# A change to a kernel

A Trainium2 kernel in raw Bass. Each change is traced through the code before it is run; then its result is given, and at the end why.

## The inputs

From the reference program:

~~~python
kernel_name = 'mk_dlrm_tower_d1_rec_r8_8f5d8a'
~~~

The reference program's inputs, by name, type and shape:

~~~text
dense_ctx: float32 [512, 16]
ids: int32 [512, 40]
tbl_0: float32 [1000, 64]
tbl_1: float32 [1250, 64]
tbl_2: float32 [1250, 64]
tbl_3: float32 [1250, 64]
tbl_4: float32 [125000, 64]
tbl_5: float32 [1000, 64]
tbl_6: float32 [125000, 64]
tbl_7: float32 [125000, 64]
tbl_8: float32 [1000, 64]
tbl_9: float32 [1250, 64]
tbl_10: float32 [1000, 64]
tbl_11: float32 [1000, 64]
tbl_12: float32 [1000, 64]
tbl_13: float32 [1250, 64]
tbl_14: float32 [1250, 64]
tbl_15: float32 [12500, 64]
tbl_16: float32 [1250, 64]
tbl_17: float32 [12500, 64]
tbl_18: float32 [12500, 64]
tbl_19: float32 [1000, 64]
tbl_20: float32 [1000, 64]
tbl_21: float32 [12500, 64]
tbl_22: float32 [1250, 64]
tbl_23: float32 [1000, 64]
tbl_24: float32 [1250, 64]
tbl_25: float32 [1000, 64]
tbl_26: float32 [12500, 64]
tbl_27: float32 [1000, 64]
tbl_28: float32 [1250, 64]
tbl_29: float32 [12500, 64]
tbl_30: float32 [12500, 64]
tbl_31: float32 [1250, 64]
tbl_32: float32 [1250, 64]
tbl_33: float32 [1000, 64]
tbl_34: float32 [1000, 64]
tbl_35: float32 [1000, 64]
tbl_36: float32 [1250, 64]
tbl_37: float32 [1250, 64]
tbl_38: float32 [1000, 64]
tbl_39: float32 [1250, 64]
W_top1: float32 [796, 512]
b_top1: float32 [512]
W_top2: float32 [512, 256]
b_top2: float32 [256]
W_top3: float32 [256, 1]
L0_rec_param: float32 [64, 780, 64]
~~~

## The kernel

This version passes the check below.

~~~python
from contextlib import ExitStack
import concourse.bass as bass
from concourse import mybir
P = 128
BATCH = 512
TABLES = 40
EMB = 64
DENSE = 16
HID1 = 512
HID2 = 256
BLOCKS = TABLES // 2
ROWBLKS = BATCH // P
QUAD = 32
F32 = mybir.dt.float32
F32R = mybir.dt.float32r
I32 = mybir.dt.int32
ALU = mybir.AluOpType
ACT = mybir.ActivationFunctionType
def plan_steps():
    steps, ends = [], []
    for m in range(BLOCKS):
        steps += [("cross", m, j) for j in range(m)] if m > 1 else [("cross", 0, 1)] * m
        if m % 2:
            steps.append(("diag", m - 1, m))
        ends.append(len(steps))
    return steps, ends
def tile_pairs():
    tiles = []
    for kind, m, j in plan_steps()[0]:
        if kind == "cross":
            tiles += [((2 * j, c), (2 * j + 1, c)) for c in (2 * m, 2 * m + 1)]
        else:
            tiles += [((2 * k, 2 * k + 1), None) for k in (m, j)]
    return tiles
def table_order(rows_of):
    first = [c for c, n in enumerate(rows_of) if n == LOOKUP_ROWS][:2 * len(LOOKED_UP)]
    assert len(first) == 2 * len(LOOKED_UP)
    others = [c for c in range(len(rows_of)) if c not in first]
    return [(first if place // 2 in LOOKED_UP else others).pop(0) for place in range(len(rows_of))]
STEPS, BLOCK_END = plan_steps()
NSTEPS = len(STEPS)
CHUNK = 4
CHUNKS = NSTEPS // CHUNK
BATCH_STEPS = 4
ZTILES = 2 * P // QUAD * QUAD // 4
ZSTEPS = ZTILES // 2
ZCHUNKS = -(-NSTEPS // ZSTEPS)
DENSE_ROW = 8
def z_row(tile, odd):
    chunk, at = divmod(tile, ZTILES)
    return chunk * P + (at % 4) * QUAD + 2 * (at // 4) + odd
RAW_SLOTS = 3
W_SLOTS = 3
X_SLOTS = 3
V_SLOTS = 3
PROD_SLOTS = 8
LOOKED_UP = (0, 3)
LOOKUP_ROWS = 1000
LOOKUP_CHUNKS = 8
LOOKUP_PARTS = LOOKUP_ROWS // LOOKUP_CHUNKS
HOT_SLOTS = 4
BLOCK_LEAD = 10
RAMP_LEAD = 4
ROW_SLOTS = 4
def block_prep_at():
    at = {0: [0, 1], 1: [2], 2: [3]}
    for m in range(4, BLOCKS):
        at.setdefault(max(BLOCK_END[m - 2], BLOCK_END[m - 1] - (RAMP_LEAD if m < 9 else BLOCK_LEAD)), []).append(m)
    return at
def chunk_prep_at():
    at = {0: [0, 1]}
    for k in range(2, CHUNKS):
        at.setdefault(CHUNK * (k - 2) + 1, []).append(k)
    return at
def dlrm_tower(nc, dense_t, ids, first_ids, tables, weights, w1, b1, w2, b2, w3, ident_in, row_no_in, out):
    assert NSTEPS % CHUNK == 0 and NSTEPS % BATCH_STEPS == 0
    prep_block, prep_chunk = block_prep_at(), chunk_prep_at()
    K1 = ZCHUNKS
    K2 = HID1 // P
    K3 = HID2 // P
    mlp_parts = [(1, k) for k in range(K1)] + [(2, k) for k in range(K2)]
    split_mlp_at = {2 * NSTEPS // 3 + 5 * i: part for i, part in enumerate(mlp_parts)}
    with ExitStack() as ctx:
        def sb(name, shape, dt):
            return ctx.enter_context(nc.sbuf_tensor(name, shape, dt))
        def sem(name):
            return ctx.enter_context(nc.semaphore(name))
        ident = sb("ident", [P, P + 2 * QUAD], F32)
        selector = sb("selector", [P, 2 * QUAD], F32)
        ids_sb = sb("ids_sb", [P, ROWBLKS, TABLES], I32)
        rows = sb("rows", [P, ROW_SLOTS, ROWBLKS, 2, EMB], F32)
        x_t = sb("x_t", [P, BLOCKS, BATCH], F32)
        x_split = sb("x_split", [P, 2, 2, BATCH], F32R)
        x_dup = sb("x_dup", [P, X_SLOTS, 2, 2, BATCH], F32R)
        raw = sb("raw", [P, RAW_SLOTS, CHUNK * P], F32)
        w_high = sb("w_high", [P, 2, CHUNK * P], F32R)
        w_low = sb("w_low", [P, 2, CHUNK * P], F32R)
        w_st = sb("w_st", [P, W_SLOTS, 2, CHUNK * P], F32R)
        prod = sb("prod", [P, PROD_SLOTS, 2, BATCH], F32)
        z_high = sb("z_high", [P, K1, BATCH], F32R)
        z_low = sb("z_low", [P, K1, BATCH], F32R)
        w3_sb = sb("w3_sb", [P, K3], F32)
        b1_sb = sb("b1_sb", [P, K2], F32)
        b2_sb = sb("b2_sb", [P, K3], F32)
        dense_sb = sb("dense_sb", [DENSE, BATCH], F32)
        row_no = sb("row_no", [P, LOOKUP_CHUNKS], F32)
        w1_raw = sb("w1_raw", [P, HID1], F32)
        w1_high = sb("w1_high", [P, K1, HID1], F32R)
        w1_low = sb("w1_low", [P, K1, HID1], F32R)
        w2_raw = w1_raw[:, 0:HID2]
        w2_high = sb("w2_high", [P, K2, HID2], F32R)
        w2_low = sb("w2_low", [P, K2, HID2], F32R)
        look_ids = prod[:, 0:PROD_SLOTS:4, :, :].bitcast(I32)
        look_rows = prod[:, 1:PROD_SLOTS:4, :, :]
        one_hot = prod[:, PROD_SLOTS - HOT_SLOTS // 2:, :, :].rearrange("p a b n -> p (a b) n")
        assert BLOCK_END[LOOKED_UP[1] - 1] <= 4 and PROD_SLOTS == 8 and LOOKUP_CHUNKS * EMB == BATCH
        h1 = prod[:, 0:2, :, :].rearrange("p a b n -> p (a b) n")
        h1_high = x_dup[:, 0, :, :, :].rearrange("p a b n -> p (a b) n")
        h1_low = x_dup[:, 1, :, :, :].rearrange("p a b n -> p (a b) n")
        h2 = prod[:, 4, :, :]
        y_sb = prod[0:1, 5, 0, :]
        v_ps = ctx.enter_context(nc.psum_tensor("v_ps", [P, V_SLOTS, 2, BATCH], F32))
        z_ps = ctx.enter_context(nc.psum_tensor("z_ps", [P, BATCH], F32))
        t_ps = ctx.enter_context(nc.psum_tensor("t_ps", [P, BATCH], F32))
        h1_ps = v_ps[:, 0:2, :, :].rearrange("p a b n -> p (a b) n")
        h2_ps = v_ps[:, 2, :, :]
        y_ps = t_ps[0:1, :]
        look_ps = z_ps[:, :]
        consts_loaded = sem("consts_loaded")
        ids_loaded = sem("ids_loaded")
        row_no_loaded = sem("row_no_loaded")
        mlp_loaded = sem("mlp_loaded")
        w1_loaded = sem("w1_loaded")
        w2_loaded = sem("w2_loaded")
        look_loaded = [sem(f"look_loaded{m}") for m in LOOKED_UP]
        one_hot_done = sem("one_hot_done")
        one_hot_used = sem("one_hot_used")
        gathered = [sem(f"gathered{m}") for m in range(BLOCKS)]
        transposed = sem("transposed")
        x_copied = sem("x_copied")
        x_low_done = sem("x_low_done")
        x_own_done = sem("x_own_done")
        x_dup_moved = [sem(f"x_dup_moved{i}") for i in range(X_SLOTS)]
        raw_loaded = [sem(f"raw_loaded{i}") for i in range(RAW_SLOTS)]
        w_high_done = sem("w_high_done")
        w_st_high = sem("w_st_high")
        w_low_done = sem("w_low_done")
        w_low_moved = [sem(f"w_low_moved{i}") for i in range(W_SLOTS)]
        v_done = sem("v_done")
        prod_done = sem("prod_done")
        reduced = sem("reduced")
        z_high_done = sem("z_high_done")
        z_low_done = sem("z_low_done")
        w1_high_done = sem("w1_high_done")
        w1_low_done = sem("w1_low_done")
        w2_high_done = sem("w2_high_done")
        w2_low_done = sem("w2_low_done")
        h1_summed = sem("h1_summed")
        h1_done = sem("h1_done")
        h1_high_done = sem("h1_high_done")
        h1_low_done = sem("h1_low_done")
        h2_summed = sem("h2_summed")
        h2_done = sem("h2_done")
        y_summed = sem("y_summed")
        y_done = sem("y_done")
        y_stored = sem("y_stored")
        block = ctx.enter_context(nc.Block())
        def selector_at(tile):
            first = QUAD - 1 - 2 * (tile % ZTILES // 4)
            return selector[:, first:first + QUAD]
        @block.sync
        def _(sp):
            def load_raw(k):
                if k >= RAW_SLOTS:
                    sp.wait_ge(w_high_done, k - RAW_SLOTS + 1)
                    sp.wait_ge(w_st_high, 2 * (k - RAW_SLOTS + 1))
                    sp.wait_ge(w_low_done, k - RAW_SLOTS + 1)
                sp.dma_start(raw[:, k % RAW_SLOTS, :], weights[:, k * CHUNK * P:(k + 1) * CHUNK * P]) \
                    .then_inc(raw_loaded[k % RAW_SLOTS], 16)
            def move_low(k):
                sp.wait_ge(w_low_done, k + 1)
                if k >= W_SLOTS:
                    sp.wait_ge(v_done, CHUNK * (k - W_SLOTS + 1))
                sp.dma_start(w_st[EMB:P, k % W_SLOTS, 0, :].bitcast(F32), w_low[0:EMB, k % 2, :].bitcast(F32)) \
                    .then_inc(w_low_moved[k % W_SLOTS], 16)
                sp.dma_start(w_st[0:EMB, k % W_SLOTS, 1, :].bitcast(F32), w_low[EMB:P, k % 2, :].bitcast(F32)) \
                    .then_inc(w_low_moved[k % W_SLOTS], 16)
            def duplicate(m):
                sp.wait_ge(x_copied, 2 * (m + 1))
                sp.wait_ge(x_low_done, m + 1)
                if m >= X_SLOTS:
                    sp.wait_ge(v_done, BLOCK_END[(m - X_SLOTS) | 1])
                for table in (1, 0):
                    other = slice((1 - table) * EMB, (2 - table) * EMB)
                    sp.dma_start(x_dup[other, m % X_SLOTS, table, :, :].bitcast(F32),
                                 x_split[table * EMB:(table + 1) * EMB, m % 2, :, :].bitcast(F32)) \
                        .then_inc(x_dup_moved[m % X_SLOTS], 16)
            def load_look_up(i):
                for table in range(2):
                    sp.dma_start(look_ids[:, i, table, :],
                                 first_ids[2 * i + table:2 * i + table + 1, :].to_broadcast([P, BATCH])) \
                        .then_inc(look_loaded[i], 16)
                    sp.dma_start(look_rows[0:LOOKUP_PARTS, i, table, :],
                                 tables[2 * LOOKED_UP[i] + table].rearrange("(p k) e -> p (k e)", k=LOOKUP_CHUNKS)) \
                        .then_inc(look_loaded[i], 16)
            sp.dma_start(row_no[:, :], row_no_in).then_inc(row_no_loaded, 16)
            load_look_up(0)
            load_raw(0)
            sp.dma_start(ident[:, :], ident_in[:, 0:P + 2 * QUAD]).then_inc(consts_loaded, 16)
            load_look_up(1)
            for k in range(1, RAW_SLOTS):
                load_raw(k)
            sp.dma_start(selector[:, :], ident_in[:, P + 2 * QUAD:]).then_inc(consts_loaded, 16)
            sp.dma_start(dense_sb[:, :], dense_t).then_inc(consts_loaded, 16)
            for t in range(NSTEPS):
                for k in prep_chunk.get(t, []):
                    if RAW_SLOTS <= k + RAW_SLOTS - 1 < CHUNKS:
                        load_raw(k + RAW_SLOTS - 1)
                    move_low(k)
                for m in prep_block.get(t, []):
                    duplicate(m)
                layer, k = split_mlp_at.get(t + 4, (0, 0))
                if layer:
                    src, dst, loaded, low_done = ((w1, w1_raw, w1_loaded, w1_low_done) if layer == 1 else
                                                  (w2, w2_raw, w2_loaded, w2_low_done))
                    if k >= 1:
                        sp.wait_ge(low_done, k)
                    elif layer == 2:
                        sp.wait_ge(w1_low_done, K1)
                    sp.dma_start(dst[:, :], src[k * P:(k + 1) * P, :]).then_inc(loaded, 16)
                if t == CHUNK:
                    sp.dma_start(b1_sb[:, :], b1).then_inc(mlp_loaded, 16)
                    sp.dma_start(b2_sb[:, :], b2).then_inc(mlp_loaded, 16)
                    sp.dma_start(w3_sb[:, :], w3).then_inc(mlp_loaded, 16)
            sp.wait_ge(y_done, 1)
            sp.dma_start(out, y_sb).then_inc(y_stored, 16)
            sp.wait_ge(y_stored, 16)
        @block.gpsimd
        def _(pool):
            def split_mlp_weights(part):
                layer, k = part
                sb_raw, high, low, high_done, low_done = (
                    (w1_raw, w1_high, w1_low, w1_high_done, w1_low_done) if layer == 1 else
                    (w2_raw, w2_high, w2_low, w2_high_done, w2_low_done))
                pool.wait_ge(high_done, k + 1)
                pool.tensor_tensor(low[:, k, :], sb_raw[:, :], high[:, k, :], ALU.subtract) \
                    .then_inc(low_done, 1)
            pool.dma_start(ids_sb[:, :, :], ids.rearrange("(k p) c -> p k c", p=P)).then_inc(ids_loaded, 16)
            pool.wait_ge(ids_loaded, 16)
            for m in range(BLOCKS):
                if m in LOOKED_UP:
                    continue
                if m >= ROW_SLOTS:
                    pool.wait_ge(transposed, m - ROW_SLOTS + 1)
                for table in range(2):
                    for k in range(ROWBLKS):
                        c = 2 * m + table
                        pool.indirect_dma_start(
                            rows[:, m % ROW_SLOTS, k, table, :], None, tables[c],
                            bass.IndirectOffsetOnAxis(ap=ids_sb[:, k, c:c + 1], axis=0),
                        ).then_inc(gathered[m], 16)
            for part in mlp_parts:
                split_mlp_weights(part)
        @block.scalar
        def _(act):
            def split_chunk(k):
                act.wait_ge(raw_loaded[k % RAW_SLOTS], 16 * (k // RAW_SLOTS + 1))
                if k >= 2:
                    act.wait_ge(w_low_done, k - 1)
                nc.scalar.activation(w_high[:, k % 2, :], raw[:, k % RAW_SLOTS, :], ACT.Copy) \
                    .then_inc(w_high_done, 1)
                if k >= W_SLOTS:
                    act.wait_ge(v_done, CHUNK * (k - W_SLOTS + 1))
                for tile in range(2):
                    half = slice(tile * EMB, (tile + 1) * EMB)
                    nc.scalar.activation(w_st[half, k % W_SLOTS, tile, :], raw[half, k % RAW_SLOTS, :],
                                         ACT.Copy).then_inc(w_st_high, 1)
            def copy_block(m):
                src = look_ps if m in LOOKED_UP else t_ps[:, :]
                act.wait_ge(transposed, m + 1)
                nc.scalar.activation(x_t[:, m, :], src, ACT.Copy).then_inc(x_copied, 1)
                if m >= 2:
                    act.wait_ge(x_dup_moved[(m - 2) % X_SLOTS], 32 * ((m - 2) // X_SLOTS + 1))
                    act.wait_ge(x_low_done, m - 1)
                nc.scalar.activation(x_split[:, m % 2, 0, :], src, ACT.Copy).then_inc(x_copied, 1)
            def own_halves(m):
                if m >= X_SLOTS:
                    act.wait_ge(v_done, BLOCK_END[(m - X_SLOTS) | 1])
                for part in range(2):
                    if part == 1:
                        act.wait_ge(x_low_done, m + 1)
                    for table in (1, 0):
                        half = slice(table * EMB, (table + 1) * EMB)
                        src = (look_ps if m in LOOKED_UP else t_ps) if part == 0 else x_split[:, m % 2, 1, :]
                        nc.scalar.activation(x_dup[half, m % X_SLOTS, table, part, :], src[half, :],
                                             ACT.Copy).then_inc(x_own_done, 1)
            def z_chunk(n):
                act.wait_ge(reduced, min((n + 1) * ZSTEPS, NSTEPS) // BATCH_STEPS)
                nc.scalar.activation(z_high[:, n, :], z_ps[:, :], ACT.Copy).then_inc(z_high_done, 1)
            for t in range(NSTEPS):
                for k in prep_chunk.get(t, []):
                    split_chunk(k)
                for m in prep_block.get(t, []):
                    copy_block(m)
                    own_halves(m)
                if t >= ZSTEPS + 4 and (t - 4) % ZSTEPS == 0:
                    z_chunk((t - 4) // ZSTEPS - 1)
                layer, k = split_mlp_at.get(t, (0, 0))
                if layer == 1:
                    act.wait_ge(w1_loaded, 16 * (k + 1))
                    nc.scalar.activation(w1_high[:, k, :], w1_raw[:, :], ACT.Copy).then_inc(w1_high_done, 1)
                if layer == 2:
                    act.wait_ge(w2_loaded, 16 * (k + 1))
                    nc.scalar.activation(w2_high[:, k, :], w2_raw[:, :], ACT.Copy).then_inc(w2_high_done, 1)
            z_chunk(ZCHUNKS - 1)
            act.wait_ge(mlp_loaded, 48)
            for i in range(K2):
                act.wait_ge(h1_summed, i + 1)
                nc.scalar.activation(h1[:, i, :], h1_ps[:, i, :], ACT.Relu, bias=b1_sb[:, i:i + 1]) \
                    .then_inc(h1_done, 1)
                nc.scalar.activation(h1_high[:, i, :], h1_ps[:, i, :], ACT.Relu, bias=b1_sb[:, i:i + 1]) \
                    .then_inc(h1_high_done, 1)
            for i in range(K3):
                act.wait_ge(h2_summed, i + 1)
                nc.scalar.activation(h2[:, i, :], h2_ps[:, i, :], ACT.Relu, bias=b2_sb[:, i:i + 1]) \
                    .then_inc(h2_done, 1)
            act.wait_ge(y_summed, 1)
            nc.scalar.activation(y_sb, y_ps, ACT.Copy).then_inc(y_done, 1)
        @block.vector
        def _(dve):
            def low_chunk(k):
                dve.wait_ge(w_high_done, k + 1)
                if k >= 2:
                    dve.wait_ge(w_low_moved[(k - 2) % W_SLOTS], 32 * ((k - 2) // W_SLOTS + 1))
                nc.vector.tensor_tensor(w_low[:, k % 2, :], raw[:, k % RAW_SLOTS, :], w_high[:, k % 2, :],
                                        ALU.subtract).then_inc(w_low_done, 1)
            def low_block(m):
                dve.wait_ge(x_copied, 2 * (m + 1))
                if m >= 2:
                    dve.wait_ge(x_dup_moved[(m - 2) % X_SLOTS], 32 * ((m - 2) // X_SLOTS + 1))
                    dve.wait_ge(x_own_done, 4 * (m - 1))
                nc.vector.tensor_tensor(x_split[:, m % 2, 1, :], x_t[:, m, :], x_split[:, m % 2, 0, :],
                                        ALU.subtract).then_inc(x_low_done, 1)
            def z_chunk(n):
                dve.wait_ge(z_high_done, n + 1)
                nc.vector.tensor_tensor(z_low[:, n, :], z_ps[:, :], z_high[:, n, :], ALU.subtract) \
                    .then_inc(z_low_done, 1)
            def multiply(t):
                kind, m, j = STEPS[t]
                dve.wait_ge(v_done, t + 1)
                if t >= PROD_SLOTS:
                    dve.wait_ge(reduced, (t - PROD_SLOTS) // BATCH_STEPS + 1)
                if j > m:
                    dve.wait_ge(x_copied, 2 * j + 1)
                if kind == "cross":
                    x = x_t[:, j, :].unsqueeze(1).to_broadcast([P, 2, BATCH])
                else:
                    x = x_t[:, m:m + 2, :]
                nc.vector.tensor_tensor(prod[:, t % PROD_SLOTS, :, :], v_ps[:, t % V_SLOTS, :, :], x,
                                        ALU.mult).then_inc(prod_done, 1)
            def one_hots(i, chunks):
                dve.wait_ge(look_loaded[i], 64)
                for k in chunks:
                    for table in range(2):
                        at = 2 * k + table
                        n = 2 * i * LOOKUP_CHUNKS + at
                        if at >= HOT_SLOTS:
                            dve.wait_ge(one_hot_used, n - HOT_SLOTS + 1 - i)
                        elif i >= 1:
                            dve.wait_ge(transposed, LOOKED_UP[i - 1] + 1)
                        nc.vector.tensor_scalar(one_hot[:, n % HOT_SLOTS, :], look_ids[:, i, table, :],
                                                row_no[:, k:k + 1], None, ALU.is_equal) \
                            .then_inc(one_hot_done, 1)
            dve.wait_ge(row_no_loaded, 16)
            one_hots(0, range(LOOKUP_CHUNKS))
            for t in range(NSTEPS):
                for k in prep_chunk.get(t, []):
                    low_chunk(k)
                for m in prep_block.get(t, []):
                    if m == 1:
                        one_hots(1, range(4))
                    elif m == 2:
                        one_hots(1, range(4, 6))
                    elif m == 3:
                        one_hots(1, range(6, LOOKUP_CHUNKS))
                    low_block(m)
                if t >= ZSTEPS + 4 and (t - 4) % ZSTEPS == 0:
                    z_chunk((t - 4) // ZSTEPS - 1)
                multiply(t)
            z_chunk(ZCHUNKS - 1)
            for i in range(K2):
                dve.wait_ge(h1_done, i + 1)
                dve.wait_ge(h1_high_done, i + 1)
                nc.vector.tensor_tensor(h1_low[:, i, :], h1[:, i, :], h1_high[:, i, :], ALU.subtract) \
                    .then_inc(h1_low_done, 1)
        @block.tensor
        def _(pe):
            def look_up_block(i, chunks):
                pe.wait_ge(look_loaded[i], 64)
                if i >= 1:
                    pe.wait_ge(x_copied, 2 * (LOOKED_UP[i - 1] + 1))
                    pe.wait_ge(x_own_done, 4 * LOOKED_UP[i - 1] + 2)
                for k in chunks:
                    for table in range(2):
                        n = 2 * (i * LOOKUP_CHUNKS + k) + table
                        pe.wait_ge(one_hot_done, n + 1)
                        last = nc.tensor.matmul(
                            look_ps[table * EMB:(table + 1) * EMB, :],
                            look_rows[0:LOOKUP_PARTS, i, table, k * EMB:(k + 1) * EMB],
                            one_hot[0:LOOKUP_PARTS, n % HOT_SLOTS, :],
                            start=(k == 0), stop=(k == LOOKUP_CHUNKS - 1))
                        done = k == LOOKUP_CHUNKS - 1 and table == 1
                        last.then_inc(transposed if done else one_hot_used, 1)
            def transpose_block(m):
                if m == 1:
                    pe.wait_ge(consts_loaded, 48)
                pe.wait_ge(gathered[m], 16 * 2 * ROWBLKS)
                if m > 1:
                    before = m - 2 if m - 1 in LOOKED_UP else m - 1
                    pe.wait_ge(x_copied, 2 * (before + 1))
                    pe.wait_ge(x_own_done, 4 * before + 2)
                for k in range(ROWBLKS):
                    last = nc.tensor.transpose(
                        t_ps[:, k * P:(k + 1) * P],
                        rows[:, m % ROW_SLOTS, k, :, :].rearrange("p c e -> p (c e)"),
                        ident[:, QUAD:QUAD + P])
                last.then_inc(transposed, 1)
            def bilinear(t):
                kind, m, j = STEPS[t]
                k, at = divmod(t, CHUNK)
                if at == 0:
                    pe.wait_ge(w_st_high, 2 * (k + 1))
                    pe.wait_ge(w_low_moved[k % W_SLOTS], 32 * (k // W_SLOTS + 1))
                newest = m if kind == "cross" else j
                pe.wait_ge(x_own_done, 4 * (newest + 1))
                pe.wait_ge(x_dup_moved[newest % X_SLOTS], 32 * (newest // X_SLOTS + 1))
                if t >= V_SLOTS:
                    pe.wait_ge(prod_done, t - V_SLOTS + 1)
                for tile in range(2):
                    blk, table = (m, tile) if kind == "cross" else ((m, j)[tile], 1)
                    for part in range(2):
                        last = nc.tensor.matmul(
                            v_ps[:, t % V_SLOTS, tile, :],
                            w_st[:, k % W_SLOTS, tile, at * P:(at + 1) * P],
                            x_dup[:, blk % X_SLOTS, table, part, :],
                            start=(part == 0), stop=(part == 1))
                last.then_inc(v_done, 1)
            def reduce_batch(n):
                t0 = n * BATCH_STEPS
                chunk = t0 // ZSTEPS
                pe.wait_ge(prod_done, t0 + BATCH_STEPS)
                if t0 % ZSTEPS == 0 and chunk >= 1:
                    pe.wait_ge(z_high_done, chunk)
                    pe.wait_ge(z_low_done, chunk)
                tiles = min(ZTILES, 2 * NSTEPS - chunk * ZTILES)
                for i in range(2 * BATCH_STEPS):
                    step, tile = t0 + i // 2, 2 * t0 + i
                    quad = tile % 4
                    at = tile % ZTILES
                    dense_follows = quad == 0 and chunk == ZCHUNKS - 1
                    last = nc.tensor.matmul(z_ps[quad * QUAD:(quad + 1) * QUAD, :], selector_at(tile),
                                            prod[:, step % PROD_SLOTS, i % 2, :],
                                            start=(at < 4), stop=(at >= tiles - 4 and not dense_follows))
                if t0 == NSTEPS - BATCH_STEPS:
                    last = nc.tensor.matmul(z_ps[0:QUAD, :],
                                            ident[0:DENSE, QUAD - DENSE_ROW:2 * QUAD - DENSE_ROW],
                                            dense_sb[:, :], start=False, stop=True)
                last.then_inc(reduced, 1)
            for t in range(NSTEPS):
                for m in prep_block.get(t, []):
                    if m == LOOKED_UP[0]:
                        look_up_block(0, range(LOOKUP_CHUNKS))
                    elif m == LOOKED_UP[1]:
                        look_up_block(1, range(LOOKUP_CHUNKS // 2, LOOKUP_CHUNKS))
                    else:
                        transpose_block(m)
                    if m == 1:
                        look_up_block(1, range(LOOKUP_CHUNKS // 2))
                bilinear(t)
                if t >= V_SLOTS and (t - V_SLOTS) % BATCH_STEPS == BATCH_STEPS - 1:
                    reduce_batch((t - V_SLOTS) // BATCH_STEPS)
            for n in range((NSTEPS - 1 - V_SLOTS - BATCH_STEPS + 1) // BATCH_STEPS + 1, NSTEPS // BATCH_STEPS):
                reduce_batch(n)
            def layer(out_ps, w_hi, w_lo, in_hi, in_lo, chunks, in_ready, summed):
                for n in range(chunks):
                    if in_ready is not None:
                        in_ready(n)
                    for p, (w, x) in enumerate(((w_hi, in_hi), (w_lo, in_hi), (w_hi, in_lo))):
                        last = nc.tensor.matmul(out_ps, w(n), x(n), start=(n == 0 and p == 0),
                                                stop=(n == chunks - 1 and p == 2))
                last.then_inc(summed, 1)
            pe.wait_ge(prod_done, NSTEPS)
            pe.wait_ge(w1_high_done, K1)
            pe.wait_ge(w1_low_done, K1)
            def z_ready(n):
                pe.wait_ge(z_high_done, n + 1)
                pe.wait_ge(z_low_done, n + 1)
            def h1_ready(n):
                pe.wait_ge(h1_high_done, n + 1)
                pe.wait_ge(h1_low_done, n + 1)
            for i in range(K2):
                cols = slice(i * P, (i + 1) * P)
                layer(h1_ps[:, i, :], lambda n: w1_high[:, n, cols], lambda n: w1_low[:, n, cols],
                      lambda n: z_high[:, n, :], lambda n: z_low[:, n, :], K1, z_ready if i == 0 else None,
                      h1_summed)
            pe.wait_ge(w2_high_done, K2)
            pe.wait_ge(w2_low_done, K2)
            for i in range(K3):
                cols = slice(i * P, (i + 1) * P)
                layer(h2_ps[:, i, :], lambda n: w2_high[:, n, cols], lambda n: w2_low[:, n, cols],
                      lambda n: h1_high[:, n, :], lambda n: h1_low[:, n, :], K2, h1_ready if i == 0 else None,
                      h2_summed)
            pe.wait_ge(mlp_loaded, 48)
            pe.wait_ge(x_copied, 2 * BLOCKS)
            for n in range(K3):
                pe.wait_ge(h2_done, n + 1)
                last = nc.tensor.matmul(y_ps, w3_sb[:, n:n + 1], h2[:, n, :], start=(n == 0),
                                        stop=(n == K3 - 1))
            last.then_inc(y_summed, 1)
def kernel(**inputs):
    import numpy as np
    import concourse.bacc as bacc
    from concourse.bass_utils import run_bass_kernel_spmd
    pair_of = {}
    for r in range(TABLES - 1):
        for c in range(r + 1, TABLES):
            pair_of[(r, c)] = len(pair_of)
    tiles = tile_pairs()
    table_at = table_order([inputs[f"tbl_{c}"].shape[0] for c in range(TABLES)])
    places = {a: i for i, a in enumerate(table_at)}
    assert sorted(places) == list(range(TABLES))
    def pair(rc):
        a, b = table_at[rc[0]], table_at[rc[1]]
        return pair_of[(min(a, b), max(a, b))], a > b
    param = np.asarray(inputs["L0_rec_param"]).transpose(1, 0, 2)
    npairs = param.shape[0]
    both_ways = np.concatenate([param, param.transpose(0, 2, 1), np.zeros((1, EMB, EMB), param.dtype)])
    order = np.array([[2 * npairs if rc is None else pair(rc)[0] + npairs * pair(rc)[1] for rc in t]
                      for t in tiles])
    weights = both_ways[order.reshape(NSTEPS, 2, 2)]
    weights = np.ascontiguousarray(weights.transpose(1, 3, 0, 2, 4).reshape(P, NSTEPS * P))
    w_top1 = np.asarray(inputs["W_top1"])
    w1 = np.zeros((ZCHUNKS * P, HID1), w_top1.dtype)
    for t, pairs in enumerate(tiles):
        for odd, rc in enumerate(pairs):
            if rc is not None:
                w1[z_row(t, odd)] = w_top1[pair(rc)[0]]
    dense_at = (ZCHUNKS - 1) * P + DENSE_ROW
    w1[dense_at:dense_at + DENSE] = w_top1[npairs:]
    consts = np.zeros((P, P + 4 * QUAD), np.float32)
    consts[:, QUAD:QUAD + P] = np.eye(P, dtype=np.float32)
    consts[0:EMB, P + 2 * QUAD + QUAD - 1] = 1.0
    consts[EMB:P, P + 2 * QUAD + QUAD] = 1.0
    arrays = {
        "dense_t": np.ascontiguousarray(np.asarray(inputs["dense_ctx"]).T),
        "ids": np.ascontiguousarray(np.asarray(inputs["ids"])[:, table_at]),
        "first_ids": np.ascontiguousarray(
            np.asarray(inputs["ids"]).T[[table_at[2 * m + i] for m in LOOKED_UP for i in range(2)]]),
        "weights": weights,
        "w1": w1,
        "b1": np.ascontiguousarray(np.asarray(inputs["b_top1"]).reshape(-1, P).T),
        "w2": np.ascontiguousarray(inputs["W_top2"]),
        "b2": np.ascontiguousarray(np.asarray(inputs["b_top2"]).reshape(-1, P).T),
        "w3": np.ascontiguousarray(np.asarray(inputs["W_top3"]).reshape(-1, P).T),
        "consts": consts,
        "row_numbers": np.arange(P * LOOKUP_CHUNKS, dtype=np.float32).reshape(P, LOOKUP_CHUNKS),
    }
    for c in range(TABLES):
        arrays[f"tbl_{c}"] = np.ascontiguousarray(inputs[f"tbl_{c}"])
    nc = bacc.Bacc("TRN2", target_bir_lowering=False, num_devices=1)
    dram = {name: nc.dram_tensor(name, a.shape, mybir.dt.from_np(a.dtype), kind="ExternalInput").ap()
            for name, a in arrays.items()}
    y = nc.dram_tensor("y", (1, BATCH), F32, kind="ExternalOutput").ap()
    dlrm_tower(nc, dram["dense_t"], dram["ids"], dram["first_ids"], [dram[f"tbl_{c}"] for c in table_at],
               dram["weights"],
               dram["w1"], dram["b1"], dram["w2"], dram["b2"], dram["w3"], dram["consts"], dram["row_numbers"], y)
    result = run_bass_kernel_spmd(nc, [arrays], core_ids=[0])
    return result.results[0]["y"].reshape(BATCH, 1)
~~~

## The check

Each version is built for the chip and then run in the instruction-level simulator with its race detector on. The run must end, and the outputs must be finite and agree with the reference within bounds. A version can fail by a data race, a semaphore race, a deadlock, NaN or inf, wrong values, a read of memory that it has not written, or a refusal by the build. The simulator fills memory that was never written with NaN and refuses most reads of bytes that still belong to an earlier tile.

## Change 1, to the kernel above

~~~diff
--- before.py
+++ after.py
@@ -68,8 +68,8 @@
         at.setdefault(max(BLOCK_END[m - 2], BLOCK_END[m - 1] - (RAMP_LEAD if m < 9 else BLOCK_LEAD)), []).append(m)
     return at
 def chunk_prep_at():
-    at = {0: [0, 1]}
-    for k in range(2, CHUNKS):
+    at = {0: [0], 1: [1], 3: [2]}
+    for k in range(3, CHUNKS):
         at.setdefault(CHUNK * (k - 2) + 1, []).append(k)
     return at
 def dlrm_tower(nc, dense_t, ids, first_ids, tables, weights, w1, b1, w2, b2, w3, ident_in, row_no_in, out):
@@ -125,7 +125,7 @@
         h1_ps = v_ps[:, 0:2, :, :].rearrange("p a b n -> p (a b) n")
         h2_ps = v_ps[:, 2, :, :]
         y_ps = t_ps[0:1, :]
-        look_ps = z_ps[:, :]
+        look_ps = (v_ps[:, V_SLOTS - 1, 0, :], z_ps[:, :])
         consts_loaded = sem("consts_loaded")
         ids_loaded = sem("ids_loaded")
         row_no_loaded = sem("row_no_loaded")
@@ -137,6 +137,7 @@
         one_hot_used = sem("one_hot_used")
         gathered = [sem(f"gathered{m}") for m in range(BLOCKS)]
         transposed = sem("transposed")
+        x_high_done = sem("x_high_done")
         x_copied = sem("x_copied")
         x_low_done = sem("x_low_done")
         x_own_done = sem("x_own_done")
@@ -186,7 +187,7 @@
                 sp.dma_start(w_st[0:EMB, k % W_SLOTS, 1, :].bitcast(F32), w_low[EMB:P, k % 2, :].bitcast(F32)) \
                     .then_inc(w_low_moved[k % W_SLOTS], 16)
             def duplicate(m):
-                sp.wait_ge(x_copied, 2 * (m + 1))
+                sp.wait_ge(x_high_done, m + 1)
                 sp.wait_ge(x_low_done, m + 1)
                 if m >= X_SLOTS:
                     sp.wait_ge(v_done, BLOCK_END[(m - X_SLOTS) | 1])
@@ -212,13 +213,15 @@
                 load_raw(k)
             sp.dma_start(selector[:, :], ident_in[:, P + 2 * QUAD:]).then_inc(consts_loaded, 16)
             sp.dma_start(dense_sb[:, :], dense_t).then_inc(consts_loaded, 16)
+            move_low(0)
             for t in range(NSTEPS):
+                for m in prep_block.get(t, []):
+                    duplicate(m)
                 for k in prep_chunk.get(t, []):
                     if RAW_SLOTS <= k + RAW_SLOTS - 1 < CHUNKS:
                         load_raw(k + RAW_SLOTS - 1)
-                    move_low(k)
-                for m in prep_block.get(t, []):
-                    duplicate(m)
+                    if k > 0:
+                        move_low(k)
                 layer, k = split_mlp_at.get(t + 4, (0, 0))
                 if layer:
                     src, dst, loaded, low_done = ((w1, w1_raw, w1_loaded, w1_low_done) if layer == 1 else
@@ -275,15 +278,14 @@
                     half = slice(tile * EMB, (tile + 1) * EMB)
                     nc.scalar.activation(w_st[half, k % W_SLOTS, tile, :], raw[half, k % RAW_SLOTS, :],
                                          ACT.Copy).then_inc(w_st_high, 1)
-            def copy_block(m):
-                src = look_ps if m in LOOKED_UP else t_ps[:, :]
+            def split_block(m):
+                src = look_ps[LOOKED_UP.index(m)] if m in LOOKED_UP else t_ps[:, :]
                 act.wait_ge(transposed, m + 1)
-                nc.scalar.activation(x_t[:, m, :], src, ACT.Copy).then_inc(x_copied, 1)
                 if m >= 2:
                     act.wait_ge(x_dup_moved[(m - 2) % X_SLOTS], 32 * ((m - 2) // X_SLOTS + 1))
                     act.wait_ge(x_low_done, m - 1)
-                nc.scalar.activation(x_split[:, m % 2, 0, :], src, ACT.Copy).then_inc(x_copied, 1)
-            def own_halves(m):
+                nc.scalar.activation(x_split[:, m % 2, 0, :], src, ACT.Copy).then_inc(x_high_done, 1)
+                nc.scalar.activation(x_t[:, m, :], src, ACT.Copy).then_inc(x_copied, 1)
                 if m >= X_SLOTS:
                     act.wait_ge(v_done, BLOCK_END[(m - X_SLOTS) | 1])
                 for part in range(2):
@@ -291,18 +293,19 @@
                         act.wait_ge(x_low_done, m + 1)
                     for table in (1, 0):
                         half = slice(table * EMB, (table + 1) * EMB)
-                        src = (look_ps if m in LOOKED_UP else t_ps) if part == 0 else x_split[:, m % 2, 1, :]
-                        nc.scalar.activation(x_dup[half, m % X_SLOTS, table, part, :], src[half, :],
-                                             ACT.Copy).then_inc(x_own_done, 1)
+                        part_src = x_split[half, m % 2, 1, :] if part else src[half, :]
+                        nc.scalar.activation(x_dup[half, m % X_SLOTS, table, part, :], part_src, ACT.Copy) \
+                            .then_inc(x_own_done, 1)
             def z_chunk(n):
                 act.wait_ge(reduced, min((n + 1) * ZSTEPS, NSTEPS) // BATCH_STEPS)
                 nc.scalar.activation(z_high[:, n, :], z_ps[:, :], ACT.Copy).then_inc(z_high_done, 1)
+            split_chunk(0)
             for t in range(NSTEPS):
+                for m in prep_block.get(t, []):
+                    split_block(m)
                 for k in prep_chunk.get(t, []):
-                    split_chunk(k)
-                for m in prep_block.get(t, []):
-                    copy_block(m)
-                    own_halves(m)
+                    if k > 0:
+                        split_chunk(k)
                 if t >= ZSTEPS + 4 and (t - 4) % ZSTEPS == 0:
                     z_chunk((t - 4) // ZSTEPS - 1)
                 layer, k = split_mlp_at.get(t, (0, 0))
@@ -335,11 +338,12 @@
                 nc.vector.tensor_tensor(w_low[:, k % 2, :], raw[:, k % RAW_SLOTS, :], w_high[:, k % 2, :],
                                         ALU.subtract).then_inc(w_low_done, 1)
             def low_block(m):
-                dve.wait_ge(x_copied, 2 * (m + 1))
+                src = look_ps[LOOKED_UP.index(m)] if m in LOOKED_UP else t_ps[:, :]
+                dve.wait_ge(x_high_done, m + 1)
                 if m >= 2:
                     dve.wait_ge(x_dup_moved[(m - 2) % X_SLOTS], 32 * ((m - 2) // X_SLOTS + 1))
                     dve.wait_ge(x_own_done, 4 * (m - 1))
-                nc.vector.tensor_tensor(x_split[:, m % 2, 1, :], x_t[:, m, :], x_split[:, m % 2, 0, :],
+                nc.vector.tensor_tensor(x_split[:, m % 2, 1, :], src, x_split[:, m % 2, 0, :],
                                         ALU.subtract).then_inc(x_low_done, 1)
             def z_chunk(n):
                 dve.wait_ge(z_high_done, n + 1)
@@ -350,8 +354,7 @@
                 dve.wait_ge(v_done, t + 1)
                 if t >= PROD_SLOTS:
                     dve.wait_ge(reduced, (t - PROD_SLOTS) // BATCH_STEPS + 1)
-                if j > m:
-                    dve.wait_ge(x_copied, 2 * j + 1)
+                dve.wait_ge(x_copied, j + 1)
                 if kind == "cross":
                     x = x_t[:, j, :].unsqueeze(1).to_broadcast([P, 2, BATCH])
                 else:
@@ -372,20 +375,22 @@
                                                 row_no[:, k:k + 1], None, ALU.is_equal) \
                             .then_inc(one_hot_done, 1)
             dve.wait_ge(row_no_loaded, 16)
-            one_hots(0, range(LOOKUP_CHUNKS))
+            one_hots(0, range(5))
+            low_chunk(0)
+            one_hots(0, range(5, LOOKUP_CHUNKS))
+            one_hots(1, range(1))
             for t in range(NSTEPS):
-                for k in prep_chunk.get(t, []):
-                    low_chunk(k)
                 for m in prep_block.get(t, []):
                     if m == 1:
-                        one_hots(1, range(4))
-                    elif m == 2:
-                        one_hots(1, range(4, 6))
-                    elif m == 3:
-                        one_hots(1, range(6, LOOKUP_CHUNKS))
+                        one_hots(1, range(1, 3))
                     low_block(m)
+                for k in prep_chunk.get(t, []):
+                    if k > 0:
+                        low_chunk(k)
                 if t >= ZSTEPS + 4 and (t - 4) % ZSTEPS == 0:
                     z_chunk((t - 4) // ZSTEPS - 1)
+                if t < 2:
+                    one_hots(1, (range(3, 4), range(4, LOOKUP_CHUNKS))[t])
                 multiply(t)
             z_chunk(ZCHUNKS - 1)
             for i in range(K2):
@@ -397,15 +402,12 @@
         def _(pe):
             def look_up_block(i, chunks):
                 pe.wait_ge(look_loaded[i], 64)
-                if i >= 1:
-                    pe.wait_ge(x_copied, 2 * (LOOKED_UP[i - 1] + 1))
-                    pe.wait_ge(x_own_done, 4 * LOOKED_UP[i - 1] + 2)
                 for k in chunks:
                     for table in range(2):
                         n = 2 * (i * LOOKUP_CHUNKS + k) + table
                         pe.wait_ge(one_hot_done, n + 1)
                         last = nc.tensor.matmul(
-                            look_ps[table * EMB:(table + 1) * EMB, :],
+                            look_ps[i][table * EMB:(table + 1) * EMB, :],
                             look_rows[0:LOOKUP_PARTS, i, table, k * EMB:(k + 1) * EMB],
                             one_hot[0:LOOKUP_PARTS, n % HOT_SLOTS, :],
                             start=(k == 0), stop=(k == LOOKUP_CHUNKS - 1))
@@ -417,8 +419,8 @@
                 pe.wait_ge(gathered[m], 16 * 2 * ROWBLKS)
                 if m > 1:
                     before = m - 2 if m - 1 in LOOKED_UP else m - 1
-                    pe.wait_ge(x_copied, 2 * (before + 1))
                     pe.wait_ge(x_own_done, 4 * before + 2)
+                    pe.wait_ge(x_low_done, before + 1)
                 for k in range(ROWBLKS):
                     last = nc.tensor.transpose(
                         t_ps[:, k * P:(k + 1) * P],
@@ -511,7 +513,8 @@
                       lambda n: h1_high[:, n, :], lambda n: h1_low[:, n, :], K2, h1_ready if i == 0 else None,
                       h2_summed)
             pe.wait_ge(mlp_loaded, 48)
-            pe.wait_ge(x_copied, 2 * BLOCKS)
+            pe.wait_ge(x_own_done, 4 * BLOCKS)
+            pe.wait_ge(x_low_done, BLOCKS)
             for n in range(K3):
                 pe.wait_ge(h2_done, n + 1)
                 last = nc.tensor.matmul(y_ps, w3_sb[:, n:n + 1], h2[:, n, :], start=(n == 0),
~~~

### Trace

1. Hunks in order.
 - `chunk_prep_at`: chunk 1 moves to t=1 and chunk 2 to t=3.
 - `look_ps`: now a pair, the bank of `v_ps` slot 2 tile 0 for block 0, and `z_ps` for block 3.
 - `x_high_done`: new; `x_copied` drops to one increment per block.
 - SP: `duplicate` waits on `x_high_done`; `move_low(0)` goes before the loop; blocks come before chunks.
 - ACT: `split_block` writes `x_split` high first, then `x_t`, then the own halves; `split_chunk(0)` is hoisted.
 - DVE: `low_block` reads PSUM, not `x_t`; `multiply` waits `x_copied, j + 1`; `one_hots` is redistributed.
 - PE: look-up waits removed; transpose and final waits swapped to `x_own_done` and `x_low_done`.

2. Schedule constants. STEPS begins (0,1) cross, (0,1) diag, (2,0), (2,1), (3,0), (3,1), (3,2), diag (2,3). BLOCK_END begins 0, 2, 4, 8, 12, 18. Blocks are prepared at t=0 (0 and 1), 1, 2, 4, 8, 14, 20, 28 and so on to 170. Chunks are at 0, 1, 3, 5, 9 and so on, all odd after 0. Every block after block 2 falls on an even t, so the swapped order matters only at t=0 and t=1, and SP, ACT and DVE all swap it.

3. Chunks. ACT's `split_chunk(0)` needs only `raw_loaded[0]`=16. DVE's `low_chunk(0)` needs `w_high_done`=1, and SP's `move_low(0)` needs `w_low_done`=1. All initial loads are issued before that SP wait. At t=1, k=1 issues `load_raw(3)`, waiting w_high 1, w_st_high 2, w_low 1. At t=3, k=2 issues `load_raw(4)`. Chunk 2 is first used by `bilinear(8)`. From k=3 the times match the old ones. The `if k > 0` guards prevent a second split of chunk 0.

4. Is a one-hot slot overwritten early? n=16..19 wait `transposed`≥1, which the sixteenth look-up matmul raises. For n=20 the wait is 20-4+1-1=16: block 0 gave 15 to `one_hot_used`, so 16 means matmul 16 is done, the previous user of slot 0. For n=28 it is 24, matmul 24. The formula `n - HOT_SLOTS + 1 - i` thus names the right matmul.

5. Can the new interleaving hang at t=0? DVE runs 16 one-hots of block 0 around `low_chunk(0)`, then n=16,17 after `transposed`=1. ACT's `split_block(0)` raises `x_high_done`=1, DVE's `low_block(0)` follows, and ACT then meets `x_low_done`=1. PE runs `transpose_block(1)` before `look_up_block(1, 0..3)`, so `transposed`=2 does not need later one-hots. DVE's chunk 2 needs `one_hot_used` 16 and 17, which PE supplies from n=16,17. `low_block(1)` needs ACT's high copy of block 1, which is available. DVE's chunk 3 needs 18 and 19, met by chunk 1. PE then completes through n=23 and runs `bilinear(0)`.

6. At t=1 DVE does `low_block(2)`, `low_chunk(1)`, then chunks 4..7 before `multiply(1)`. Chunk 6 needs `one_hot_used`=24, from PE's second look-up at t=2. PE gets there through `transpose_block(2)` (`x_own_done`≥6, `x_low_done`≥2) and `bilinear(1)` (own 8, dup slot 1 at 32). Since t<3, no `prod_done` wait stands in its way. No cycle. ACT at t=1 needs only `transposed`=3, dup slot 0 and low counts, then `raw_loaded[1]`.

7. Aliases in `prod`. `look_ids` occupies slots 0 and 4, `look_rows` 1 and 5, one-hots 6 and 7. `multiply(0)` writes slot 0 after all DVE one-hots of i=0; slot 4 is written at t=4, after one-hots ended at t=1. Slots 1 and 5 are covered by `v_done` 2 and 6, which follow the relevant PE look-ups. Slot 6 follows `v_done`=7. The Trainium skill states that matmuls start and complete in program order, so those values cover the reads.

8. Does `bilinear(2)` overwrite `look_ps[0]` while block 0 is read? It waits `x_own_done`≥12. ACT emits block 0's high and `x_t` copies before those increments and waits for `x_low_done`≥1 on the way, so the DVE read is finished too. ScalarE is strict FIFO by the Trainium skill.

9. Does `reduce_batch(0)` at t=6 overwrite `z_ps`? `bilinear(4)`, earlier on PE, waits `x_own_done`≥16. That follows ACT's `x_t` copy of block 3 and `x_low_done`≥4. The removed `x_copied` waits in `look_up_block` guarded one bank shared by blocks 0 and 3; the banks now differ. Starts at k=0 for tables 0 and 1 touch quadrants 0-1 and 2-3 separately.

10. `t_ps` reuse: `transpose_block(4)` has before=2, waiting own 10 and low 3. Own 10 is block 2's second part-0 copy, after the high and `x_t` reads; low 3 is the new DVE read. Block 19 waits for block 18 likewise. The final `y_ps` write waits 80 and 20. All readers are accounted for.

11. `x_split` parity: ACT waits dup of m-2 and `x_low_done`≥m-1; DVE waits `x_high_done`≥m+1 and own 4(m-1). For m=3: dup slot 1 at 32, low 2, own 8; ACT's own halves wait `v_done`≥2. For m=5, `v_done`≥8, already issued by PE before its t=8 transpose. `x_low_done` no longer implies that `x_t` is written, but `multiply` now waits `x_copied, j + 1`: 2 for t=0 and diag (0,1), 20 for the last diag. `x_t` slots are never reused.

12. Legality: the subtraction takes one PSUM F32 input and one SBUF input, both starting at partition 0, and writes SBUF; `z_chunk` has the same form. The tuple is always indexed before slicing, and `part_src` slices partitions only once. No SBUF growth.

13. Same-bank use by two engines: after `x_high_done`, ACT copies `x_t` from the bank that DVE's `low_block` reads, and nothing orders these two reads. The Trainium skill says ScalarE-read with VectorE-read of one bank and quadrant raises a collision on the chip. The bytes have no writer at that time, so no value depends on the order. Whether the simulator's detector reports two reads is not shown by the printed lines. This remains the one open exposure, and it occurs for every block.

14. Weighing: every write-read order is closed, waits have no cycle, and values are the same subtraction as before. The riskiest new access is `low_block`'s PSUM read. Its bytes are protected from overwrite by `pe.wait_ge(x_low_done, before + 1)` and, for look-ups, by the own-half waits. The forecast is a pass; a bank conflict on the paired reads would be the first failure if read pairs are counted.

Verdict before the run: it passes the check (chance of passing: 66 in 100).

### Result

The version failed with a data race.

~~~text
PsumBankConflict: PSUM bank conflict (core 0): DVE READ(v_ps) and the earlier Activation READ(v_ps) both use PSUM bank 4, partitions 0-31, and nothing orders them: the earlier instruction is Activation instruction #7 and engine DVE is only synchronized with Activation instructions through #4.
Prior Instruction I-1060 : ACT Activation out=[dt.float32r@x_dup_set:[[6144, 64], [1, 512]]] in=[dt.float32@v_ps_set+2048:[[3072, 64], [1, 512]], 0, 1, 0] func=ActivationFunctionType.Copy  update:S[x_own_done]++1
Current Instruction I-1656 : DVE TensorTensor wait:S[x_high_done]>=1 out=[dt.float32r@x_split_set+512:[[2048, 128], [1, 512]]] in=[dt.float32@v_ps_set+2048:[[3072, 128], [1, 512]], dt.float32r@x_split_set:[[2048, 128], [1, 512]]] op=AluOpType.subtract  update:S[x_low_done]++1
~~~

## Trying a fix

Step 13 found this fault. The read of `v_ps` bank 4 in `low_block` (I-1656) waits only for `x_high_done`>=1, so ACT's own-half copy (I-1060) is unordered; the `x_t` copy is too. ACT must wait for `x_low_done` before both, for `z_ps` and `t_ps` also.

~~~diff
--- before.py
+++ after.py
@@ -286,10 +286,9 @@
                     act.wait_ge(x_low_done, m - 1)
                 nc.scalar.activation(x_split[:, m % 2, 0, :], src, ACT.Copy).then_inc(x_high_done, 1)
+                act.wait_ge(x_low_done, m + 1)
                 nc.scalar.activation(x_t[:, m, :], src, ACT.Copy).then_inc(x_copied, 1)
                 if m >= X_SLOTS:
                     act.wait_ge(v_done, BLOCK_END[(m - X_SLOTS) | 1])
                 for part in range(2):
-                    if part == 1:
-                        act.wait_ge(x_low_done, m + 1)
                     for table in (1, 0):
                         half = slice(table * EMB, (table + 1) * EMB)
~~~

ACT's high copy precedes the DVE read through `x_high_done`, and the moved wait puts the `x_t` and own-half reads after it, in all three banks. The new risk is a cycle: `low_block(m)` needs only block m's high copy and older blocks' own halves and moves, and on DVE it precedes every `multiply` that waits for that block's `x_copied`. No cycle results. A fault hidden by the first one, in the redistributed one-hots or chunk order, is the remaining doubt. Chance of passing: 88 in 100.

The patched version passed the check.

The run confirms that the pair is now ordered; the patched version was not run on a chip. The patch cures the fault and keeps DVE's PSUM read, giving up the overlap of that read with ACT's `x_t` and part-0 copies. "ACT must wait" is too strong: DVE could wait for `x_own_done` at `4 * m + 2` instead, though that form was not run. PE's two `x_low_done` waits are now implied by its `x_own_done` waits.

## Why change 1 failed

The rule that decides the case is in the Trainium skill's PSUM page: two different engines may not access one bank and 32-partition quadrant at the same time, reads against reads included. Before the change DVE read `x_t` in SBUF, so ACT was the only reader of the block's bank.

A chip would likely be harmed when the reads overlap: that page measured `PSUM_COLLISION` on ScalarE-read with VectorE-read, mostly with wrong data.

The trace in hindsight. Step 13 found the place and cited the rule, then set it aside: "no value depends on the order". That tested a read pair by the standard of ordinary memory. The page it cited says colliding readers mostly get wrong data. The pair was unordered for every block, yet step 14 ranked it below a pass and called every write-read order closed, a test that leaves read pairs out.

Step 12 is right that the operand form is the same as in `z_chunk`, but the ordering is not. There ACT has a single read of `z_ps` before it raises `z_high_done`, so DVE's read follows it, whereas `split_block` reads on after its increment. Step 13's pair was also too narrow: it named the `x_t` copy and left out the part-0 own-half copies, which the patched version orders as well.

To carry over. When a change makes a second engine read a PSUM bank, list every access the first engine still makes to that bank after the increment the second waits on. An unordered pair of accesses by two different engines to one bank and quadrant is a fault on trn2, even if both are reads.
